# DLRM tower in raw Bass: the two left-over pair units and the dense features regrouped in the first top layer, with retimed steps

A Trainium2 kernel in raw Bass, reviewed for correctness before it was run.

## The reference

~~~python
import numpy as np
import jax
import jax.numpy as jnp
def _softmax(x, axis=-1):
    return jax.nn.softmax(x, axis=axis)
def _gelu(x):
    return jax.nn.gelu(x, approximate=True)
def _silu(x):
    return jax.nn.silu(x)
def _sigmoid(x):
    return jax.nn.sigmoid(x)
def _layernorm(x, axis=-1, eps=1e-05):
    m = jnp.mean(x, axis=axis, keepdims=True)
    v = jnp.var(x, axis=axis, keepdims=True)
    return (x - m) / jnp.sqrt(v + eps)
def _scatter_add(tgt, idx, src, axis=0):
    return tgt.at[idx].add(src)
def _segment_sum(src, seg, n):
    return jax.ops.segment_sum(src, seg, n)
kernel_name = 'mk_dlrm_tower_d1_rec_r8_ed173d'
def setup_inputs(seed: int=0):
    np.random.seed(seed)
    _w = jnp.asarray
    def _rec_inputs():
        import jax
        import jax.numpy as jnp
        _tk = jax.random.key(seed)
        dense_ctx = jax.random.normal(jax.random.fold_in(_tk, 190), (512, 16), jnp.float32)
        ids = jnp.stack([jax.random.randint(jax.random.fold_in(_tk, 200 + f), (512,), 0, v, jnp.int32) for f, v in enumerate([12500, 1000, 12500, 1000, 12500, 1000, 1250, 12500, 1250, 1000, 1250, 125000, 12500, 1250, 125000, 12500, 12500, 1000, 1250, 1000, 12500, 1000, 12500, 1000, 1000, 1250, 12500, 1250, 1250, 1000, 125000, 125000, 12500, 12500, 1250, 125000, 125000, 1250, 1000, 1250])], axis=1)
        tbl_0 = 0.05 * jax.random.normal(jax.random.fold_in(_tk, 500 + 0), (12500, 32), jnp.float32)
        tbl_1 = 0.05 * jax.random.normal(jax.random.fold_in(_tk, 500 + 1), (1000, 32), jnp.float32)
        tbl_2 = 0.05 * jax.random.normal(jax.random.fold_in(_tk, 500 + 2), (12500, 32), jnp.float32)
        tbl_3 = 0.05 * jax.random.normal(jax.random.fold_in(_tk, 500 + 3), (1000, 32), jnp.float32)
        tbl_4 = 0.05 * jax.random.normal(jax.random.fold_in(_tk, 500 + 4), (12500, 32), jnp.float32)
        tbl_5 = 0.05 * jax.random.normal(jax.random.fold_in(_tk, 500 + 5), (1000, 32), jnp.float32)
        tbl_6 = 0.05 * jax.random.normal(jax.random.fold_in(_tk, 500 + 6), (1250, 32), jnp.float32)
        tbl_7 = 0.05 * jax.random.normal(jax.random.fold_in(_tk, 500 + 7), (12500, 32), jnp.float32)
        tbl_8 = 0.05 * jax.random.normal(jax.random.fold_in(_tk, 500 + 8), (1250, 32), jnp.float32)
        tbl_9 = 0.05 * jax.random.normal(jax.random.fold_in(_tk, 500 + 9), (1000, 32), jnp.float32)
        tbl_10 = 0.05 * jax.random.normal(jax.random.fold_in(_tk, 500 + 10), (1250, 32), jnp.float32)
        tbl_11 = 0.05 * jax.random.normal(jax.random.fold_in(_tk, 500 + 11), (125000, 32), jnp.float32)
        tbl_12 = 0.05 * jax.random.normal(jax.random.fold_in(_tk, 500 + 12), (12500, 32), jnp.float32)
        tbl_13 = 0.05 * jax.random.normal(jax.random.fold_in(_tk, 500 + 13), (1250, 32), jnp.float32)
        tbl_14 = 0.05 * jax.random.normal(jax.random.fold_in(_tk, 500 + 14), (125000, 32), jnp.float32)
        tbl_15 = 0.05 * jax.random.normal(jax.random.fold_in(_tk, 500 + 15), (12500, 32), jnp.float32)
        tbl_16 = 0.05 * jax.random.normal(jax.random.fold_in(_tk, 500 + 16), (12500, 32), jnp.float32)
        tbl_17 = 0.05 * jax.random.normal(jax.random.fold_in(_tk, 500 + 17), (1000, 32), jnp.float32)
        tbl_18 = 0.05 * jax.random.normal(jax.random.fold_in(_tk, 500 + 18), (1250, 32), jnp.float32)
        tbl_19 = 0.05 * jax.random.normal(jax.random.fold_in(_tk, 500 + 19), (1000, 32), jnp.float32)
        tbl_20 = 0.05 * jax.random.normal(jax.random.fold_in(_tk, 500 + 20), (12500, 32), jnp.float32)
        tbl_21 = 0.05 * jax.random.normal(jax.random.fold_in(_tk, 500 + 21), (1000, 32), jnp.float32)
        tbl_22 = 0.05 * jax.random.normal(jax.random.fold_in(_tk, 500 + 22), (12500, 32), jnp.float32)
        tbl_23 = 0.05 * jax.random.normal(jax.random.fold_in(_tk, 500 + 23), (1000, 32), jnp.float32)
        tbl_24 = 0.05 * jax.random.normal(jax.random.fold_in(_tk, 500 + 24), (1000, 32), jnp.float32)
        tbl_25 = 0.05 * jax.random.normal(jax.random.fold_in(_tk, 500 + 25), (1250, 32), jnp.float32)
        tbl_26 = 0.05 * jax.random.normal(jax.random.fold_in(_tk, 500 + 26), (12500, 32), jnp.float32)
        tbl_27 = 0.05 * jax.random.normal(jax.random.fold_in(_tk, 500 + 27), (1250, 32), jnp.float32)
        tbl_28 = 0.05 * jax.random.normal(jax.random.fold_in(_tk, 500 + 28), (1250, 32), jnp.float32)
        tbl_29 = 0.05 * jax.random.normal(jax.random.fold_in(_tk, 500 + 29), (1000, 32), jnp.float32)
        tbl_30 = 0.05 * jax.random.normal(jax.random.fold_in(_tk, 500 + 30), (125000, 32), jnp.float32)
        tbl_31 = 0.05 * jax.random.normal(jax.random.fold_in(_tk, 500 + 31), (125000, 32), jnp.float32)
        tbl_32 = 0.05 * jax.random.normal(jax.random.fold_in(_tk, 500 + 32), (12500, 32), jnp.float32)
        tbl_33 = 0.05 * jax.random.normal(jax.random.fold_in(_tk, 500 + 33), (12500, 32), jnp.float32)
        tbl_34 = 0.05 * jax.random.normal(jax.random.fold_in(_tk, 500 + 34), (1250, 32), jnp.float32)
        tbl_35 = 0.05 * jax.random.normal(jax.random.fold_in(_tk, 500 + 35), (125000, 32), jnp.float32)
        tbl_36 = 0.05 * jax.random.normal(jax.random.fold_in(_tk, 500 + 36), (125000, 32), jnp.float32)
        tbl_37 = 0.05 * jax.random.normal(jax.random.fold_in(_tk, 500 + 37), (1250, 32), jnp.float32)
        tbl_38 = 0.05 * jax.random.normal(jax.random.fold_in(_tk, 500 + 38), (1000, 32), jnp.float32)
        tbl_39 = 0.05 * jax.random.normal(jax.random.fold_in(_tk, 500 + 39), (1250, 32), jnp.float32)
        _rk = jax.random.fold_in(_tk, 7)
        W_top1 = 0.0354441 * jax.random.normal(jax.random.fold_in(_tk, 801), (796, 512), jnp.float32)
        W_top2 = 0.0441942 * jax.random.normal(jax.random.fold_in(_tk, 802), (512, 256), jnp.float32)
        W_top3 = 0.0625 * jax.random.normal(jax.random.fold_in(_tk, 803), (256, 1), jnp.float32)
        b_top1 = jnp.zeros((512,), jnp.float32)
        b_top2 = jnp.zeros((256,), jnp.float32)
        return (dense_ctx, ids, tbl_0, tbl_1, tbl_2, tbl_3, tbl_4, tbl_5, tbl_6, tbl_7, tbl_8, tbl_9, tbl_10, tbl_11, tbl_12, tbl_13, tbl_14, tbl_15, tbl_16, tbl_17, tbl_18, tbl_19, tbl_20, tbl_21, tbl_22, tbl_23, tbl_24, tbl_25, tbl_26, tbl_27, tbl_28, tbl_29, tbl_30, tbl_31, tbl_32, tbl_33, tbl_34, tbl_35, tbl_36, tbl_37, tbl_38, tbl_39, W_top1, b_top1, W_top2, b_top2, W_top3)
    dense_ctx, ids, tbl_0, tbl_1, tbl_2, tbl_3, tbl_4, tbl_5, tbl_6, tbl_7, tbl_8, tbl_9, tbl_10, tbl_11, tbl_12, tbl_13, tbl_14, tbl_15, tbl_16, tbl_17, tbl_18, tbl_19, tbl_20, tbl_21, tbl_22, tbl_23, tbl_24, tbl_25, tbl_26, tbl_27, tbl_28, tbl_29, tbl_30, tbl_31, tbl_32, tbl_33, tbl_34, tbl_35, tbl_36, tbl_37, tbl_38, tbl_39, W_top1, b_top1, W_top2, b_top2, W_top3 = _rec_inputs()
    def _L0_rec_setup():
        import jax, jax.numpy as jnp
        import numpy as np
        NUM_FIELDS = 40
        EMBED_DIM = 32
        BATCH = 512
        NUM_PAIRS = NUM_FIELDS * (NUM_FIELDS - 1) // 2
        key = jax.random.key(seed)
        k1, k2 = jax.random.split(key)
        inputs = jax.random.normal(k1, (BATCH, NUM_FIELDS, EMBED_DIM), dtype=jnp.float32)
        std = (2.0 / (EMBED_DIM + EMBED_DIM)) ** 0.5
        bilinear_matrices = jax.random.normal(k2, (NUM_PAIRS, EMBED_DIM, EMBED_DIM), dtype=jnp.float32) * std
        return {'inputs': inputs, 'bilinear_matrices': bilinear_matrices}
    _L0_rec_all = _L0_rec_setup()
    _L0_rec_in = {k: v for k, v in _L0_rec_all.items() if k in ('bilinear_matrices',)}
    del _L0_rec_all
    return {'dense_ctx': dense_ctx, 'ids': ids, 'tbl_0': tbl_0, 'tbl_1': tbl_1, 'tbl_2': tbl_2, 'tbl_3': tbl_3, 'tbl_4': tbl_4, 'tbl_5': tbl_5, 'tbl_6': tbl_6, 'tbl_7': tbl_7, 'tbl_8': tbl_8, 'tbl_9': tbl_9, 'tbl_10': tbl_10, 'tbl_11': tbl_11, 'tbl_12': tbl_12, 'tbl_13': tbl_13, 'tbl_14': tbl_14, 'tbl_15': tbl_15, 'tbl_16': tbl_16, 'tbl_17': tbl_17, 'tbl_18': tbl_18, 'tbl_19': tbl_19, 'tbl_20': tbl_20, 'tbl_21': tbl_21, 'tbl_22': tbl_22, 'tbl_23': tbl_23, 'tbl_24': tbl_24, 'tbl_25': tbl_25, 'tbl_26': tbl_26, 'tbl_27': tbl_27, 'tbl_28': tbl_28, 'tbl_29': tbl_29, 'tbl_30': tbl_30, 'tbl_31': tbl_31, 'tbl_32': tbl_32, 'tbl_33': tbl_33, 'tbl_34': tbl_34, 'tbl_35': tbl_35, 'tbl_36': tbl_36, 'tbl_37': tbl_37, 'tbl_38': tbl_38, 'tbl_39': tbl_39, 'W_top1': W_top1, 'b_top1': b_top1, 'W_top2': W_top2, 'b_top2': b_top2, 'W_top3': W_top3, 'L0_rec_bilinear_matrices': _L0_rec_in['bilinear_matrices']}
def reference(dense_ctx, ids, tbl_0, tbl_1, tbl_2, tbl_3, tbl_4, tbl_5, tbl_6, tbl_7, tbl_8, tbl_9, tbl_10, tbl_11, tbl_12, tbl_13, tbl_14, tbl_15, tbl_16, tbl_17, tbl_18, tbl_19, tbl_20, tbl_21, tbl_22, tbl_23, tbl_24, tbl_25, tbl_26, tbl_27, tbl_28, tbl_29, tbl_30, tbl_31, tbl_32, tbl_33, tbl_34, tbl_35, tbl_36, tbl_37, tbl_38, tbl_39, W_top1, b_top1, W_top2, b_top2, W_top3, L0_rec_bilinear_matrices):
    import jax
    import jax.numpy as jnp
    def _L0_rec_ref(inputs, bilinear_matrices):
        import jax, jax.numpy as jnp
        import numpy as np
        NUM_FIELDS = 40
        EMBED_DIM = 32
        BATCH = 512
        NUM_PAIRS = NUM_FIELDS * (NUM_FIELDS - 1) // 2
        num_fields = inputs.shape[1]
        iidx, jidx = jnp.triu_indices(num_fields, k=1)
        xi = inputs[:, iidx, :]
        xj = inputs[:, jidx, :]
        out = jnp.einsum('bpd,pde,bpe->bp', xi, bilinear_matrices, xj)
        return out
    e = jnp.stack([tbl_0[ids[:, 0]], tbl_1[ids[:, 1]], tbl_2[ids[:, 2]], tbl_3[ids[:, 3]], tbl_4[ids[:, 4]], tbl_5[ids[:, 5]], tbl_6[ids[:, 6]], tbl_7[ids[:, 7]], tbl_8[ids[:, 8]], tbl_9[ids[:, 9]], tbl_10[ids[:, 10]], tbl_11[ids[:, 11]], tbl_12[ids[:, 12]], tbl_13[ids[:, 13]], tbl_14[ids[:, 14]], tbl_15[ids[:, 15]], tbl_16[ids[:, 16]], tbl_17[ids[:, 17]], tbl_18[ids[:, 18]], tbl_19[ids[:, 19]], tbl_20[ids[:, 20]], tbl_21[ids[:, 21]], tbl_22[ids[:, 22]], tbl_23[ids[:, 23]], tbl_24[ids[:, 24]], tbl_25[ids[:, 25]], tbl_26[ids[:, 26]], tbl_27[ids[:, 27]], tbl_28[ids[:, 28]], tbl_29[ids[:, 29]], tbl_30[ids[:, 30]], tbl_31[ids[:, 31]], tbl_32[ids[:, 32]], tbl_33[ids[:, 33]], tbl_34[ids[:, 34]], tbl_35[ids[:, 35]], tbl_36[ids[:, 36]], tbl_37[ids[:, 37]], tbl_38[ids[:, 38]], tbl_39[ids[:, 39]]], axis=1)
    z = _L0_rec_ref(e, L0_rec_bilinear_matrices)
    z = z.reshape(z.shape[0], -1)
    h = jnp.concatenate([z, dense_ctx], axis=1)
    h = jnp.maximum(h @ W_top1 + b_top1, 0.0)
    h = jnp.maximum(h @ W_top2 + b_top2, 0.0)
    y = h @ W_top3
    return y
_drawn_inputs = setup_inputs
def setup_inputs(seed=0):
    import zlib
    import numpy as np
    out = dict(_drawn_inputs(seed))
    spreads = {'b_top1': (0.0, 0.1), 'b_top2': (0.0, 0.1)}
    factors = {'tbl_0': 3.545,
     'tbl_1': 3.496,
     'tbl_2': 3.452,
     'tbl_3': 2.998,
     'tbl_4': 3.186,
     'tbl_5': 3.057,
     'tbl_6': 3.445,
     'tbl_7': 3.457,
     'tbl_8': 2.914,
     'tbl_9': 3.097,
     'tbl_10': 3.108,
     'tbl_11': 3.366,
     'tbl_12': 2.848,
     'tbl_13': 3.184,
     'tbl_14': 3.05,
     'tbl_15': 3.273,
     'tbl_16': 3.224,
     'tbl_17': 3.118,
     'tbl_18': 3.545,
     'tbl_19': 3.353,
     'tbl_20': 2.893,
     'tbl_21': 3.4,
     'tbl_22': 3.086,
     'tbl_23': 3.026,
     'tbl_24': 3.35,
     'tbl_25': 3.405,
     'tbl_26': 3.024,
     'tbl_27': 3.334,
     'tbl_28': 3.02,
     'tbl_29': 3.127,
     'tbl_30': 3.025,
     'tbl_31': 2.921,
     'tbl_32': 3.287,
     'tbl_33': 3.074,
     'tbl_34': 3.175,
     'tbl_35': 3.076,
     'tbl_36': 3.409,
     'tbl_37': 3.197,
     'tbl_38': 3.402,
     'tbl_39': 3.211}
    for name, (base, spread) in spreads.items():
        noise = np.random.default_rng([zlib.crc32(name.encode()), seed]).standard_normal(out[name].shape)
        drawn = base * np.exp(spread * noise) if base else spread * noise
        out[name] = jnp.asarray(drawn.astype(out[name].dtype))
    for name, factor in factors.items():
        out[name] = (out[name] * factor).astype(out[name].dtype)
    return out
~~~

## The kernel before

This version passed the check below.

~~~python
from contextlib import ExitStack
import numpy as np
import concourse.bass as bass
from concourse import mybir
F32 = mybir.dt.float32
I32 = mybir.dt.int32
I16 = mybir.dt.int16
U16 = mybir.dt.uint16
U8 = mybir.dt.uint8
BF16 = mybir.dt.bfloat16
ALU = mybir.AluOpType
ACT = mybir.ActivationFunctionType
P = 128
BATCH, FIELDS, DIM, DENSE = 512, 40, 32, 16
G = P // DIM
GROUPS = FIELDS // G
COUPLES = GROUPS // 2
UNITS = GROUPS * GROUPS // 2
PER_BLOCK = DIM // G
BLOCKS = -(-UNITS // PER_BLOCK)
N1, N2 = 512, 256
M1, M2 = N1 // P, N2 // P
FIELD = [
    [1, 3, 5, 9], [17, 19, 21, 23], [0, 2, 4, 7], [6, 8, 10, 13], [12, 15, 16, 20],
    [18, 25, 27, 28], [22, 26, 32, 33], [11, 14, 30, 31], [35, 36, 24, 29], [38, 34, 37, 39],
]
HOT_POS = [0, 1, 3, 5]
HOT_ROWS = [8, 8, 10, 10]
HOTS = len(HOT_POS)
MAX_ROWS = max(HOT_ROWS)
ROUND = [(o, r) for o in range(HOTS) for r in range(HOT_ROWS[o])]
GATHER_POS = [t for t in range(GROUPS) if t not in HOT_POS]
GATHERS = len(GATHER_POS)
CHUNKS = BATCH // DIM
UNIT = [(0, 0), (1, 1), (3, 0), (3, 1), (2, 0), (2, 1), (2, 2), (3, 3)] + [(5, u) for u in range(4)]
UNIT += [(4, u) for u in range(4)] + [(4, 4), (5, 5)]
for c in (3, 4):
    UNIT += [(t, u) for t in (2 * c, 2 * c + 1) for u in range(2 * c)] + [(2 * c, 2 * c), (2 * c + 1, 2 * c + 1)]
INNER_PLACE = [0, 1, 3, 2]
MIX_RING = 2
MIX = [(0, 0, P, True), (0, 0, DIM, False), (1, 0, 2 * DIM, False), (1, 2 * DIM, P, True),
       (2, 0, P, False), (2, 3 * DIM, P, True)]
Y_SLOTS = 3
PROD_UNITS = 4
LAG = 2
WARM = 24
HOT_RING = 4
OCTET_RING = 2
FIRST_HIGH = 4
SPLIT_PARTS = [2, 1, 1, 1]
SPLIT = [(o, part) for o in range(HOTS) for part in range(SPLIT_PARTS[o])]
PICK_BANK = [("t", "z"), (0, 1), (2, 3), (4, 5)]
MAT_CHUNKS = [2, 2, 4, 4, 6, 6, 8, 8, 10]
MAT0 = [sum(MAT_CHUNKS[:c]) for c in range(len(MAT_CHUNKS) + 1)]
SEL_COLS = DIM - G
PARTS = [(0, 3), (3, 5)]
LATE_BLOCK = PARTS[-1][1]
L1_STEP = [(i, m, b) for i in range(len(PARTS)) for m in range(M1) for b in range(*PARTS[i])]
LATE_SLOT = [(2 * UNITS - 3 + n) % Y_SLOTS for n in range(Y_SLOTS)]
LATE_BANK = [2 * LATE_SLOT[0], 2 * LATE_SLOT[0] + 1, 2 * LATE_SLOT[1], 2 * LATE_SLOT[1] + 1]
LATE_READ = [2 * UNITS - 2, 2 * UNITS - 2, 2 * UNITS - 1, 2 * UNITS - 1]
L2_BANK = [2 * LATE_SLOT[2], 2 * LATE_SLOT[2] + 1]
AFTER = {
    "split": [0, 0, 4, 8, 16],
    "l1": [18, 24, 26, 27, 28, 29, 30, 31, 32, 35, 37, 38, 43, 44, 45, 46, 47, 48, 49, 49],
    "turn": [0, 11, 18, 24, 32, 39],
    "early": [17, 17, 17, 17, 17, 17, 26, 26, 26, 26, 26, 26],
    "mix": [2, 3, 3, 4, 4, 4, 4, 4, 6, 6, 6, 7, 9, 9, 10, 13, 13, 15, 15, 15, 15, 16, 16, 16, 22, 23, 24, 24,
        24, 25, 25, 26, 26, 26, 27, 27, 35, 37, 38, 41, 42, 42, 42, 43, 45, 46, 47, 47],
}
def last_unit(b):
    return min((b + 1) * PER_BLOCK, UNITS) - 1
def schedule():
    steps = []
    for j in range(len(ROUND)):
        steps.append(("hot", j))
        steps += [("mix", n) for n, after in enumerate(AFTER["early"]) if after == j]
    for k in range(-1, UNITS + LAG):
        if 0 <= k < UNITS:
            steps.append(("unit", k))
        if k >= LAG:
            steps.append(("sum", k - LAG))
            b, r = divmod(k - LAG, PER_BLOCK)
            if k - LAG == last_unit(b):
                steps.append(("z", b))
        steps += [("l1", n) for n, after in enumerate(AFTER["l1"]) if after == k]
        steps += [("mix", len(AFTER["early"]) + n) for n, after in enumerate(AFTER["mix"]) if after == k]
    return steps
def vector_schedule():
    steps = [("hot", j) for j in range(len(ROUND))]
    for k in range(UNITS):
        steps += [("turn", g) for g, before in enumerate(AFTER["turn"]) if before == k]
        steps.append(("unit", k))
        steps += [("join", (i - 1) * M1 + m) for (i, m, b), after in zip(L1_STEP, AFTER["l1"])
                  if after == k and i > 0 and b == PARTS[i][1] - 1]
    return steps
def picked(o):
    return sum(HOT_ROWS[:o + 1]) - 1
def ends_bank(what, k):
    if what == "l1":
        return L1_STEP[k][2] == PARTS[L1_STEP[k][0]][1] - 1
    return what == "hot" and k in [picked(o) for o in range(HOTS)]
def bass_dlrm_tower(nc, ids, rows, hot_ids, numbers, hot_tables, dense, mats, w1, b1, w2, b2, w3, select, out):
    steps = schedule()
    fills = [s for s in steps if ends_bank(*s)]
    def read_by_vector(what, k):
        return what == "l1" and L1_STEP[k][0] > 0
    def outs(some):
        return sum(2 if what == "hot" else 1 for what, k in some if not read_by_vector(what, k))
    def bank_free(engine, k):
        before = fills[:fills.index(("l1", k))]
        if read_by_vector(*before[-1]):
            engine.wait_ge(joined, len([s for s in before if read_by_vector(*s)]))
        else:
            engine.wait_ge(t_out, outs(before))
    def x_there(engine, t):
        if t in HOT_POS:
            engine.wait_ge(t_out, 2 * HOT_POS.index(t) + 2)
        else:
            engine.wait_ge(turned, GATHER_POS.index(t) + 1)
    def mix_slot(g, s):
        return GROUPS + 3 * (g % (2 * MIX_RING)) + s if s < G - 1 else g ^ 1
    with ExitStack() as ctx:
        def sb(name, shape, dt=F32):
            return ctx.enter_context(nc.sbuf_tensor(name, shape, dt))
        def ps(name, shape, dt=F32):
            return ctx.enter_context(nc.psum_tensor(name, shape, dt))
        def sem(name):
            return ctx.enter_context(nc.semaphore(name))
        ids_sb = sb("ids_sb", [P, 2, GATHERS * CHUNKS], I32)
        row = sb("row", [P, GATHERS * CHUNKS], I32)
        x_rows = sb("x_rows", [P, GATHERS, CHUNKS, DIM])
        xt = sb("xt", [P, GROUPS + 3 * 2 * MIX_RING, BATCH])
        m_sb = sb("m_sb", [P, UNITS, P])
        prod = sb("prod", [P, PROD_UNITS, G, BATCH])
        z_t = sb("z_t", [P, BLOCKS, BATCH])
        y = sb("y", [P, P])
        w2_sb = sb("w2_sb", [P, M1, N2])
        w3_sb = sb("w3_sb", [P, M2, DIM])
        b1_sb = sb("b1_sb", [P, M1])
        b2_sb = sb("b2_sb", [P, M2])
        sel = sb("sel", [P, SEL_COLS + DIM])
        dense_sb = sb("dense_sb", [P, BATCH])
        hot_id = sb("hot_id", [P, HOTS, G * BATCH], I16)
        number = sb("number", [P, HOTS, MAX_ROWS])
        hot = sb("hot", [P, HOT_RING, G, BATCH], BF16)
        table = sb("table", [P, HOTS, G, MAX_ROWS * DIM])
        octet = sb("octet", [P, OCTET_RING, 2, G, MAX_ROWS * DIM], BF16)
        scratch = sb("scratch", [P, 1])
        layer_cols = hot_id[:].rearrange("p o c -> p (o c)").bitcast(F32)
        h1 = layer_cols[:, 0:M1 * BATCH].rearrange("p (m b) -> p m b", m=M1)
        h2 = layer_cols[:, M1 * BATCH:(M1 + M2) * BATCH].rearrange("p (c b) -> p c b", c=M2)
        weight_cols = table[:].rearrange("p o f c -> p (o f c)")
        w1_sb = weight_cols[:, 0:BLOCKS * N1].rearrange("p (b n) -> p b n", b=BLOCKS)
        def ones(j):
            return hot[:, j % HOT_RING, :, :]
        def halves(words, dtype):
            return words.bitcast(dtype).rearrange("p (c two) -> p c two", two=2)
        y_ps = ps("y_ps", [P, 2 * Y_SLOTS, BATCH])
        z_ps = ps("z_ps", [P, BATCH])
        t_ps = ps("t_ps", [P, BATCH])
        def pick_bank(o, n):
            bank = PICK_BANK[o][n]
            return {"t": t_ps, "z": z_ps}[bank][:] if bank in ("t", "z") else y_ps[:, bank, :]
        ids_in = sem("ids_in")
        cleared = sem("cleared")
        row_done = sem("row_done")
        number_in = sem("number_in")
        hot_id_in = [sem(f"hot_id_in{o}") for o in range(HOTS)]
        table_in = [sem(f"table_in{o}") for o in range(HOTS)]
        sel_in = sem("sel_in")
        dense_in = sem("dense_in")
        w1_in = sem("w1_in")
        head_in = sem("head_in")
        gathered = [sem(f"gathered{g}") for g in range(GATHERS)]
        mats_in = [sem(f"mats_in{c}") for c in range(len(MAT_CHUNKS))]
        split = sem("split")
        hot_done = sem("hot_done")
        hot_used = sem("hot_used")
        turned = sem("turned")
        mixed = sem("mixed")
        part_done = sem("part_done")
        joined = sem("joined")
        t_out = sem("t_out")
        y_done = sem("y_done")
        prod_done = sem("prod_done")
        sum_done = sem("sum_done")
        z_out = sem("z_out")
        z_last = sem("z_last")
        l1_done = sem("l1_done")
        l1_added = sem("l1_added")
        l1_out = sem("l1_out")
        l2_done = sem("l2_done")
        l2_out = sem("l2_out")
        l3_done = sem("l3_done")
        y_out = sem("y_out")
        stored = sem("stored")
        block = ctx.enter_context(nc.Block())
        @block.gpsimd
        def _(pool):
            pool.wait_ge(ids_in, 16)
            nc.gpsimd.tensor_tensor(row[:], ids_sb[:, 0, :], ids_sb[:, 1, :], ALU.add).then_inc(row_done, 1)
            pool.wait_ge(row_done, 1)
            for g in range(GATHERS):
                for c in range(CHUNKS):
                    n = g * CHUNKS + c
                    pool.indirect_dma_start(out=x_rows[:, g, c, :], out_offset=None, in_=rows,
                                            in_offset=bass.IndirectOffsetOnAxis(ap=row[:, n:n + 1], axis=0)
                                            ).then_inc(gathered[g], 16)
        @block.sync
        def _(sp):
            def load_mats(c):
                sp.dma_start(m_sb[:, MAT0[c]:MAT0[c + 1], :], mats[:, MAT0[c]:MAT0[c + 1], :]).then_inc(mats_in[c], 16)
            def load_hot_ids(o):
                sp.dma_start(hot_id[:, o, :], hot_ids[:, o, :]).then_inc(hot_id_in[o], 16)
            def load_tables(o):
                cols = slice(0, HOT_ROWS[o] * DIM)
                sp.dma_start(table[:, o, :, cols], hot_tables[:, o, :, cols]).then_inc(table_in[o], 16)
            sp.dma_start(ids_sb[:], ids).then_inc(ids_in, 16)
            for o in range(HOTS):
                load_hot_ids(o)
                load_tables(o)
            for c in range(4):
                load_mats(c)
            sp.dma_start(dense_sb[:], dense).then_inc(dense_in, 16)
            for c in range(4, len(MAT_CHUNKS)):
                load_mats(c)
            sp.dma_start(b1_sb[:], b1).then_inc(head_in, 16)
            sp.dma_start(b2_sb[:], b2).then_inc(head_in, 16)
            sp.dma_start(w3_sb[:], w3).then_inc(head_in, 16)
            sp.wait_ge(hot_used, picked(2) + 1)
            sp.dma_start(w1_sb[:], w1).then_inc(w1_in, 16)
            sp.dma_start(w2_sb[:], w2).then_inc(head_in, 16)
            sp.wait_ge(y_out, 1)
            sp.dma_start(out.rearrange("(q b) o -> q (b o)", q=G), y[0:P:DIM, :]).then_inc(stored, 16)
            sp.wait_ge(stored, 16)
        @block.scalar
        def _(act):
            act.dma_start(number[:], numbers).then_inc(number_in, 16)
            act.dma_start(sel[:], select).then_inc(sel_in, 16)
            act.wait_ge(cleared, 1)
            nc.scalar.activation(scratch[:], prod[:, 0, 0, 0:1], ACT.Copy)
            for what, k in steps:
                if what == "hot":
                    for n in [n for n, j in enumerate(AFTER["split"]) if j == k]:
                        o, part = SPLIT[n]
                        act.wait_ge(table_in[o], 16)
                        if o >= OCTET_RING:
                            act.wait_ge(hot_used, picked(o - OCTET_RING) + 1)
                        count = HOT_ROWS[o] * DIM // SPLIT_PARTS[o]
                        cols = slice(part * count, (part + 1) * count)
                        octets = table[:, o, :, cols].bitcast(U8).rearrange("p f (c four) -> p f c four", four=4)
                        nc.scalar.activation(octet[:, o % OCTET_RING, 0, :, cols], octets[:, :, :, 1], ACT.Copy,
                                             scale=256.0).then_inc(split, 1)
                        nc.scalar.activation(octet[:, o % OCTET_RING, 1, :, cols], octets[:, :, :, 0],
                                             ACT.Copy).then_inc(split, 1)
                if what == "hot" and ends_bank(what, k):
                    o = ROUND[k][0]
                    act.wait_ge(hot_used, k + 1)
                    words = xt[:, HOT_POS[o], :]
                    nc.scalar.activation(halves(words, BF16)[:, :, 1], pick_bank(o, 0), ACT.Copy).then_inc(t_out, 1)
                    nc.scalar.activation(halves(words, U16)[:, :, 0], pick_bank(o, 1), ACT.Copy).then_inc(t_out, 1)
                if what == "l1" and ends_bank(what, k) and L1_STEP[k][0] == 0:
                    m = L1_STEP[k][1]
                    if m == 0:
                        act.wait_ge(head_in, 16 * 4)
                    act.wait_ge(part_done, m + 1)
                    nc.scalar.activation(h1[:, m, :], t_ps[:], ACT.Identity, bias=b1_sb[:, m:m + 1]).then_inc(t_out, 1)
                if what == "mix":
                    g, n = divmod(k, len(MIX))
                    s, p0, p1, own = MIX[n]
                    if n == 0 and g >= 2 * MIX_RING:
                        act.wait_ge(prod_done, 2 * UNIT.index((g - 2 * MIX_RING, g - 2 * MIX_RING)) + 2)
                    if n == 0:
                        x_there(act, g)
                        x_there(act, g ^ 1)
                    if n in (1, 5):
                        act.wait_ge(mixed, k)
                    nc.scalar.activation(xt[p0:p1, mix_slot(g, s), :], xt[p0:p1, g if own else g ^ 1, :],
                                         ACT.Copy).then_inc(mixed, 1)
                if what == "z" and k < BLOCKS - 1:
                    act.wait_ge(sum_done, last_unit(k) + 1)
                    nc.scalar.activation(z_t[:, k, :], z_ps[:], ACT.Copy).then_inc(z_out, 1)
            for m in range(M1):
                act.wait_ge(l1_added, m + 1)
                nc.scalar.activation(h1[:, m, :], h1[:, m, :], ACT.Relu).then_inc(l1_out, 1)
            for c in range(M2):
                act.wait_ge(l2_done, c + 1)
                nc.scalar.activation(h2[:, c, :], y_ps[:, L2_BANK[c], :], ACT.Relu,
                                     bias=b2_sb[:, c:c + 1]).then_inc(l2_out, 1)
            act.wait_ge(l3_done, 1)
            nc.scalar.activation(y[:], t_ps[:, 0:P], ACT.Copy).then_inc(y_out, 1)
        @block.vector
        def _(dve):
            nc.vector.memset(prod[:, 0, 0, :], 0.0).then_inc(cleared, 1)
            dve.wait_ge(number_in, 16)
            for what, k in vector_schedule():
                if what == "hot":
                    o, r = ROUND[k]
                    if r == 0:
                        dve.wait_ge(hot_id_in[o], 16)
                    if k >= HOT_RING:
                        dve.wait_ge(hot_used, k - HOT_RING + 1)
                    nc.vector.tensor_scalar(ones(k).rearrange("p f b -> p (f b)"), hot_id[:, o, :],
                                            number[:, o, r:r + 1], None, ALU.is_equal).then_inc(hot_done, 1)
                if what == "turn":
                    t = GATHER_POS[k]
                    dve.wait_ge(gathered[k], 16 * CHUNKS)
                    nc.vector.transpose(xt[:, t, :], x_rows[:, k, :, :].rearrange("p c d -> p (c d)")).then_inc(turned, 1)
                if what == "join":
                    dve.wait_ge(part_done, M1 + k + 1)
                    if k >= M1:
                        dve.wait_ge(joined, k - M1 + 1)
                    nc.vector.tensor_tensor(h1[:, k % M1, :], t_ps[:], h1[:, k % M1, :], ALU.add).then_inc(joined, 1)
                if what == "unit":
                    t, u = UNIT[k]
                    if u != t and all(v == w or v != t for v, w in UNIT[:k]):
                        x_there(dve, t)
                    if u == t:
                        dve.wait_ge(mixed, len(MIX) * (t + 1))
                        x_there(dve, t ^ 1)
                        third = mix_slot(t, 2)
                        partners = [xt[:, mix_slot(t, 0):mix_slot(t, 0) + 2, :],
                                    xt[:, t ^ 1:third + 1:third - (t ^ 1), :]]
                    else:
                        partners = [xt[:, t, :].unsqueeze(1).to_broadcast([P, 2, BATCH])] * 2
                    for half in range(2):
                        slot = (2 * k + half) % Y_SLOTS
                        dve.wait_ge(y_done, 2 * k + half + 1)
                        if half == 0 and k >= PROD_UNITS:
                            dve.wait_ge(sum_done, k - PROD_UNITS + 1)
                        nc.vector.tensor_tensor(prod[:, k % PROD_UNITS, 2 * half:2 * half + 2, :],
                                                y_ps[:, 2 * slot:2 * slot + 2, :], partners[half],
                                                ALU.mult).then_inc(prod_done, 1)
            dve.wait_ge(dense_in, 16)
            dve.wait_ge(sum_done, UNITS)
            nc.vector.tensor_tensor(z_t[:, BLOCKS - 1, :], z_ps[:], dense_sb[:], ALU.add).then_inc(z_last, 1)
            dve.wait_ge(joined, M1 * (len(PARTS) - 1))
            for m in range(M1):
                dve.wait_ge(l1_done, m + 1)
                nc.vector.tensor_tensor(h1[:, m, :], y_ps[:, LATE_BANK[m], :], h1[:, m, :], ALU.add).then_inc(l1_added, 1)
        @block.tensor
        def _(pe):
            chunks_seen = 0
            def by_columns(bank, weights, columns, start, stop):
                for q in range(G):
                    last = nc.tensor.matmul(bank[q * DIM:(q + 1) * DIM, :], weights[:, q * DIM:(q + 1) * DIM], columns,
                                            start=start, stop=stop, skip_group_check=True)
                return last
            def late_blocks(parts):
                for m in parts:
                    pe.wait_ge(prod_done, LATE_READ[m])
                    for b in range(LATE_BLOCK, BLOCKS - 1):
                        pe.wait_ge(z_out, b + 1)
                        by_columns(y_ps[:, LATE_BANK[m], :], w1_sb[:, b, m * P:(m + 1) * P], z_t[:, b, :],
                                   b == LATE_BLOCK, False)
            def pick(k, piece):
                o, r = ROUND[k]
                bank = pick_bank(o, min(piece, 1))
                rows = slice(r * DIM, (r + 1) * DIM)
                for f in range(G):
                    if piece == 0:
                        weights = halves(table[:, o, f, rows], BF16)[:, :, 1]
                    else:
                        weights = octet[:, o % OCTET_RING, piece - 1, f, rows]
                    last = nc.tensor.matmul(bank[f * DIM:(f + 1) * DIM, :], weights, ones(k)[:, f, :],
                                            start=(r == 0 and piece < 2), stop=(r == HOT_ROWS[o] - 1 and piece != 1),
                                            skip_group_check=True)
                return last
            pe.wait_ge(cleared, 1)
            zeros = prod[:, 0, 0, :].bitcast(BF16)
            for _ in range(WARM):
                nc.tensor.matmul(y_ps[:, 0, :], zeros[:, BATCH:BATCH + P], zeros[:, 0:BATCH], start=True, stop=True)
            for what, k in steps:
                if what == "hot":
                    o, r = ROUND[k]
                    part = r * SPLIT_PARTS[o] // HOT_ROWS[o]
                    fresh = r * SPLIT_PARTS[o] % HOT_ROWS[o] == 0
                    if r == 0:
                        pe.wait_ge(table_in[o], 16)
                    if k == 0:
                        for ahead in range(FIRST_HIGH):
                            pe.wait_ge(hot_done, ahead + 1)
                            pick(ahead, 0)
                    elif k >= FIRST_HIGH:
                        pe.wait_ge(hot_done, k + 1)
                        pick(k, 0)
                    for n in (1, 2):
                        if fresh:
                            pe.wait_ge(split, 2 * SPLIT.index((o, part)) + n)
                        last = pick(k, n)
                    last.then_inc(hot_used, 1)
                if what == "l1":
                    i, m, b = L1_STEP[k]
                    first, end = PARTS[i]
                    if i == 0 and m == 0 and b == first:
                        pe.wait_ge(w1_in, 16)
                    if b == first:
                        bank_free(pe, k + end - first - 1)
                    pe.wait_ge(z_out, b + 1)
                    last = by_columns(t_ps[:], w1_sb[:, b, m * P:(m + 1) * P], z_t[:, b, :],
                                      b == first, b == end - 1)
                    if b == end - 1:
                        last.then_inc(part_done, 1)
                if what == "unit":
                    t, u = UNIT[k]
                    if MAT0[chunks_seen] <= k:
                        pe.wait_ge(mats_in[chunks_seen], 16)
                        chunks_seen += 1
                    if all(w != u for _, w in UNIT[:k]):
                        x_there(pe, u)
                    for s in range(G):
                        half = 2 * k + s // 2
                        slot = half % Y_SLOTS
                        place = INNER_PLACE[s] if t == u else s
                        if s % 2 == 0 and half < Y_SLOTS:
                            pe.wait_ge(t_out, 2 * half + 4)
                        elif s % 2 == 0:
                            pe.wait_ge(prod_done, half - Y_SLOTS + 1)
                        rows = slice(s * DIM, (s + 1) * DIM)
                        last = nc.tensor.matmul(y_ps[:, 2 * slot + place % 2, :], m_sb[rows, k, :], xt[rows, u, :],
                                                start=True, stop=True)
                        if s % 2 == 1:
                            last.then_inc(y_done, 1)
                if what == "sum":
                    b, r = divmod(k, PER_BLOCK)
                    first = r == 0
                    if k == 0:
                        pe.wait_ge(sel_in, 16)
                        pe.wait_ge(t_out, 2)
                    if r == 0 and b >= 1:
                        pe.wait_ge(z_out, b)
                    pe.wait_ge(prod_done, 2 * k + 2)
                    window = sel[:, SEL_COLS - G * r:SEL_COLS - G * r + DIM]
                    for s in range(G):
                        place = INNER_PLACE[s] if UNIT[k][0] == UNIT[k][1] else s
                        last = nc.tensor.matmul(z_ps[s * DIM:(s + 1) * DIM, :], window, prod[:, k % PROD_UNITS, place, :],
                                                start=first, stop=(k == last_unit(b)), skip_group_check=True)
                    last.then_inc(sum_done, 1)
                    if k == UNITS - 2:
                        late_blocks((0, 1))
            late_blocks((2, 3))
            pe.wait_ge(z_last, 1)
            for m in range(M1):
                by_columns(y_ps[:, LATE_BANK[m], :], w1_sb[:, BLOCKS - 1, m * P:(m + 1) * P],
                           z_t[:, BLOCKS - 1, :], False, True).then_inc(l1_done, 1)
            for m in range(M1):
                pe.wait_ge(l1_out, m + 1)
                for c in range(M2):
                    last = by_columns(y_ps[:, L2_BANK[c], :], w2_sb[:, m, c * P:(c + 1) * P], h1[:, m, :],
                                      m == 0, m == M1 - 1)
                    if m == M1 - 1:
                        last.then_inc(l2_done, 1)
            pe.wait_ge(joined, M1 * (len(PARTS) - 1))
            for c in range(M2):
                pe.wait_ge(l2_out, c + 1)
                for q in range(G):
                    last = nc.tensor.matmul(t_ps[q * DIM:(q + 1) * DIM, 0:P], w3_sb[:, c, :],
                                            h2[:, c, q * P:(q + 1) * P],
                                            start=(c == 0), stop=(c == M2 - 1), skip_group_check=True)
            last.then_inc(l3_done, 1)
def pair_index(i, j):
    return i * FIELDS - i * (i + 1) // 2 + j - i - 1
def kernel(**inputs):
    import concourse.bacc as bacc
    from concourse.bass_utils import run_bass_kernel_spmd
    a = {k: np.asarray(v) for k, v in inputs.items()}
    pairs = a["L0_rec_bilinear_matrices"]
    w_top1 = a["W_top1"]
    mats = np.zeros((G, DIM, UNITS, G, DIM), pairs.dtype)
    w1 = np.zeros((BLOCKS, P, N1), w_top1.dtype)
    for k, (t, u) in enumerate(UNIT):
        b, r = divmod(k, PER_BLOCK)
        for s in range(G):
            for jj in range(G):
                i, j = FIELD[u][s], FIELD[t][jj]
                if t == u and jj <= s:
                    j = FIELD[t ^ 1][jj]
                if t == u and jj == s and t % 2 == 1:
                    continue
                mats[s, :, k, jj, :] = pairs[pair_index(i, j)] if i < j else pairs[pair_index(j, i)].T
                w1[b, DIM * s + G * r + jj] = w_top1[pair_index(min(i, j), max(i, j))]
    dense = np.zeros((P, BATCH), a["dense_ctx"].dtype)
    for q in range(DENSE):
        w1[BLOCKS - 1, DIM * (q // G) + DIM - G + q % G] = w_top1[FIELDS * (FIELDS - 1) // 2 + q]
        dense[DIM * (q // G) + DIM - G + q % G] = a["dense_ctx"][:, q]
    select = np.zeros((P, SEL_COLS + DIM), np.float32)
    for p in range(P):
        select[p, SEL_COLS + p // DIM] = 1.0
    ids = np.ascontiguousarray(a["ids"])
    w3 = np.zeros((P, M2, DIM), a["W_top3"].dtype)
    w3[:, :, 0] = a["W_top3"].reshape(M2, P).T
    lower = ids.view(np.int16).reshape(BATCH, FIELDS, 2)[:, :, 0]
    gather_fields = [f for t in GATHER_POS for f in FIELD[t]]
    by_chunk = ids[:, gather_fields].reshape(CHUNKS, DIM, GATHERS, G)
    sizes = [len(a[f"tbl_{f}"]) for f in gather_fields]
    starts = np.array([sum(sizes[:n]) for n in range(len(sizes))], np.int32).reshape(GATHERS, G)
    first_rows = np.broadcast_to(starts.T[:, None, :, None], (G, DIM, GATHERS, CHUNKS))
    hot_fields = [f for p in HOT_POS for f in FIELD[p]]
    numbers = np.zeros((P, HOTS, MAX_ROWS), np.float32)
    for o in range(HOTS):
        n = HOT_ROWS[o]
        numbers[:, o, :n] = np.arange(P * n).reshape(P, n)
    hot_tables = np.zeros((P, HOTS, G, MAX_ROWS, DIM), np.float32)
    for o, t in enumerate(HOT_POS):
        for f in range(G):
            rows = a[f"tbl_{FIELD[t][f]}"]
            padded = np.zeros((P * HOT_ROWS[o], DIM), rows.dtype)
            padded[:len(rows)] = rows
            hot_tables[:, o, f, :HOT_ROWS[o]] = padded.reshape(P, HOT_ROWS[o], DIM)
    arrays = {
        "ids": np.stack([by_chunk.transpose(3, 1, 2, 0), first_rows]).reshape(2, P, GATHERS * CHUNKS).transpose(1, 0, 2),
        "rows": np.concatenate([a[f"tbl_{f}"] for f in gather_fields]),
        "hot_ids": np.broadcast_to(lower[:, hot_fields].T.reshape(1, HOTS, G * BATCH), (P, HOTS, G * BATCH)),
        "numbers": numbers,
        "hot_tables": hot_tables.reshape(P, HOTS, G, MAX_ROWS * DIM),
        "dense": dense,
        "mats": mats.reshape(P, UNITS, P),
        "w1": w1.transpose(1, 0, 2),
        "b1": a["b_top1"].reshape(M1, P).T,
        "w2": a["W_top2"].reshape(M1, P, N2).transpose(1, 0, 2),
        "b2": a["b_top2"].reshape(M2, P).T,
        "w3": w3,
        "select": select,
    }
    arrays = {k: np.ascontiguousarray(v) for k, v in arrays.items()}
    nc = bacc.Bacc("TRN2", target_bir_lowering=False, num_devices=1)
    dram = {k: nc.dram_tensor(k, v.shape, mybir.dt.from_np(v.dtype), kind="ExternalInput").ap() for k, v in arrays.items()}
    out = nc.dram_tensor("out", (BATCH, 1), F32, kind="ExternalOutput").ap()
    bass_dlrm_tower(nc, out=out, **dram)
    r = run_bass_kernel_spmd(nc, [arrays], core_ids=[0])
    return r.results[0]["out"]
~~~

## The change

Fifty pair units do not divide into blocks of eight, so the old kernel ended with a seventh, nearly empty block on the critical tail. The new version sums the first two units as a small block of their own. It copies their 32 useful rows into `left` four times, once per row strip, and multiplies each strip by a 32-row weight slice, one strip per quarter of the layer's outputs. The 16 dense features are written by DMA into z rows that odd diagonal units leave at zero, so the separate dense add on VectorE disappears. The `AFTER` tables are retimed to suit.

~~~diff
--- before.py
+++ after.py
@@ -16,9 +16,10 @@
 GROUPS = FIELDS // G
 COUPLES = GROUPS // 2
 UNITS = GROUPS * GROUPS // 2
 PER_BLOCK = DIM // G
-BLOCKS = -(-UNITS // PER_BLOCK)
+BLOCKS = UNITS // PER_BLOCK
+LEFT = UNITS - BLOCKS * PER_BLOCK
 N1, N2 = 512, 256
 M1, M2 = N1 // P, N2 // P
 FIELD = [
     [1, 3, 5, 9], [17, 19, 21, 23], [0, 2, 4, 7], [6, 8, 10, 13], [12, 15, 16, 20],
@@ -35,8 +36,9 @@
 UNIT = [(0, 0), (1, 1), (3, 0), (3, 1), (2, 0), (2, 1), (2, 2), (3, 3)] + [(5, u) for u in range(4)]
 UNIT += [(4, u) for u in range(4)] + [(4, 4), (5, 5)]
 for c in (3, 4):
     UNIT += [(t, u) for t in (2 * c, 2 * c + 1) for u in range(2 * c)] + [(2 * c, 2 * c), (2 * c + 1, 2 * c + 1)]
+DENSE_UNIT = [k for k in range(UNITS) if UNIT[k][0] == UNIT[k][1] and UNIT[k][0] % 2 == 1][:DENSE // G]
 INNER_PLACE = [0, 1, 3, 2]
 MIX_RING = 2
 MIX = [(0, 0, P, True), (0, 0, DIM, False), (1, 0, 2 * DIM, False), (1, 2 * DIM, P, True),
        (2, 0, P, False), (2, 3 * DIM, P, True)]
@@ -61,16 +63,20 @@
 LATE_READ = [2 * UNITS - 2, 2 * UNITS - 2, 2 * UNITS - 1, 2 * UNITS - 1]
 L2_BANK = [2 * LATE_SLOT[2], 2 * LATE_SLOT[2] + 1]
 AFTER = {
     "split": [0, 0, 4, 8, 16],
-    "l1": [18, 24, 26, 27, 28, 29, 30, 31, 32, 35, 37, 38, 43, 44, 45, 46, 47, 48, 49, 49],
-    "turn": [0, 11, 18, 24, 32, 39],
+    "l1": [18, 24, 28, 29, 30, 31, 32, 33, 34, 38, 39, 40, 41, 44, 45, 46, 47, 48, 51, 51],
+    "turn": [0, 10, 18, 24, 32, 40],
     "early": [17, 17, 17, 17, 17, 17, 26, 26, 26, 26, 26, 26],
-    "mix": [2, 3, 3, 4, 4, 4, 4, 4, 6, 6, 6, 7, 9, 9, 10, 13, 13, 15, 15, 15, 15, 16, 16, 16, 22, 23, 24, 24,
-        24, 25, 25, 26, 26, 26, 27, 27, 35, 37, 38, 41, 42, 42, 42, 43, 45, 46, 47, 47],
+    "mix": [-1, -1, 3, 4, 4, 7, 7, 7, 7, 9, 9, 10, 11, 11, 12, 13, 16, 16, 16, 16, 17, 17, 17, 18, 21, 23, 23,
+        23, 24, 24, 24, 24, 24, 24, 26, 28, 40, 41, 41, 46, 46, 46, 46, 46, 47, 48, 49, 50],
 }
+def z_place(k):
+    return (BLOCKS, k) if k < LEFT else divmod(k - LEFT, PER_BLOCK)
 def last_unit(b):
-    return min((b + 1) * PER_BLOCK, UNITS) - 1
+    return LEFT - 1 if b == BLOCKS else LEFT + (b + 1) * PER_BLOCK - 1
+def copied(b):
+    return 1 if b == BLOCKS else b + 2
 def schedule():
     steps = []
     for j in range(len(ROUND)):
         steps.append(("hot", j))
@@ -79,9 +85,9 @@
         if 0 <= k < UNITS:
             steps.append(("unit", k))
         if k >= LAG:
             steps.append(("sum", k - LAG))
-            b, r = divmod(k - LAG, PER_BLOCK)
+            b, r = z_place(k - LAG)
             if k - LAG == last_unit(b):
                 steps.append(("z", b))
         steps += [("l1", n) for n, after in enumerate(AFTER["l1"]) if after == k]
         steps += [("mix", len(AFTER["early"]) + n) for n, after in enumerate(AFTER["mix"]) if after == k]
@@ -92,8 +98,10 @@
         steps += [("turn", g) for g, before in enumerate(AFTER["turn"]) if before == k]
         steps.append(("unit", k))
         steps += [("join", (i - 1) * M1 + m) for (i, m, b), after in zip(L1_STEP, AFTER["l1"])
                   if after == k and i > 0 and b == PARTS[i][1] - 1]
+    steps += [("join", (i - 1) * M1 + m) for (i, m, b), after in zip(L1_STEP, AFTER["l1"])
+              if after >= UNITS and i > 0 and b == PARTS[i][1] - 1]
     return steps
 def picked(o):
     return sum(HOT_ROWS[:o + 1]) - 1
 def ends_bank(what, k):
@@ -132,16 +140,16 @@
         x_rows = sb("x_rows", [P, GATHERS, CHUNKS, DIM])
         xt = sb("xt", [P, GROUPS + 3 * 2 * MIX_RING, BATCH])
         m_sb = sb("m_sb", [P, UNITS, P])
         prod = sb("prod", [P, PROD_UNITS, G, BATCH])
-        z_t = sb("z_t", [P, BLOCKS, BATCH])
+        z_t = sb("z_t", [P, BLOCKS + 1, BATCH])
+        left = sb("left", [P, BATCH])
         y = sb("y", [P, P])
         w2_sb = sb("w2_sb", [P, M1, N2])
         w3_sb = sb("w3_sb", [P, M2, DIM])
         b1_sb = sb("b1_sb", [P, M1])
         b2_sb = sb("b2_sb", [P, M2])
         sel = sb("sel", [P, SEL_COLS + DIM])
-        dense_sb = sb("dense_sb", [P, BATCH])
         hot_id = sb("hot_id", [P, HOTS, G * BATCH], I16)
         number = sb("number", [P, HOTS, MAX_ROWS])
         hot = sb("hot", [P, HOT_RING, G, BATCH], BF16)
         table = sb("table", [P, HOTS, G, MAX_ROWS * DIM])
@@ -150,9 +158,11 @@
         layer_cols = hot_id[:].rearrange("p o c -> p (o c)").bitcast(F32)
         h1 = layer_cols[:, 0:M1 * BATCH].rearrange("p (m b) -> p m b", m=M1)
         h2 = layer_cols[:, M1 * BATCH:(M1 + M2) * BATCH].rearrange("p (c b) -> p c b", c=M2)
         weight_cols = table[:].rearrange("p o f c -> p (o f c)")
-        w1_sb = weight_cols[:, 0:BLOCKS * N1].rearrange("p (b n) -> p b n", b=BLOCKS)
+        w1_all = weight_cols[:, 0:BLOCKS * N1 + P]
+        w1_sb = w1_all[:, 0:BLOCKS * N1].rearrange("p (b n) -> p b n", b=BLOCKS)
+        w1_left = w1_all[:, BLOCKS * N1:]
         def ones(j):
             return hot[:, j % HOT_RING, :, :]
         def halves(words, dtype):
             return words.bitcast(dtype).rearrange("p (c two) -> p c two", two=2)
@@ -168,9 +178,10 @@
         number_in = sem("number_in")
         hot_id_in = [sem(f"hot_id_in{o}") for o in range(HOTS)]
         table_in = [sem(f"table_in{o}") for o in range(HOTS)]
         sel_in = sem("sel_in")
-        dense_in = sem("dense_in")
+        dense_in = [sem(f"dense_in{n}") for n in range(len(DENSE_UNIT))]
+        left_in = sem("left_in")
         w1_in = sem("w1_in")
         head_in = sem("head_in")
         gathered = [sem(f"gathered{g}") for g in range(GATHERS)]
         mats_in = [sem(f"mats_in{c}") for c in range(len(MAT_CHUNKS))]
@@ -185,9 +196,8 @@
         y_done = sem("y_done")
         prod_done = sem("prod_done")
         sum_done = sem("sum_done")
         z_out = sem("z_out")
-        z_last = sem("z_last")
         l1_done = sem("l1_done")
         l1_added = sem("l1_added")
         l1_out = sem("l1_out")
         l2_done = sem("l2_done")
@@ -221,17 +231,29 @@
                 load_hot_ids(o)
                 load_tables(o)
             for c in range(4):
                 load_mats(c)
-            sp.dma_start(dense_sb[:], dense).then_inc(dense_in, 16)
             for c in range(4, len(MAT_CHUNKS)):
                 load_mats(c)
             sp.dma_start(b1_sb[:], b1).then_inc(head_in, 16)
             sp.dma_start(b2_sb[:], b2).then_inc(head_in, 16)
             sp.dma_start(w3_sb[:], w3).then_inc(head_in, 16)
             sp.wait_ge(hot_used, picked(2) + 1)
-            sp.dma_start(w1_sb[:], w1).then_inc(w1_in, 16)
+            sp.dma_start(w1_all, w1).then_inc(w1_in, 16)
             sp.dma_start(w2_sb[:], w2).then_inc(head_in, 16)
+            for n, k in enumerate(DENSE_UNIT):
+                b, r = z_place(k)
+                first = G * r
+                sp.wait_ge(z_out, copied(b))
+                sp.dma_start(z_t[first:first + (G - 1) * (DIM + 1) + 1:DIM + 1, b, :],
+                             dense[:, n, :]).then_inc(dense_in[n], 16)
+                if b == BLOCKS:
+                    sp.wait_ge(dense_in[n], 16)
+                    rows = G * LEFT
+                    for q in range(G):
+                        for f in range(G):
+                            sp.dma_start(left[q * DIM + f * rows:q * DIM + (f + 1) * rows, :],
+                                         z_t[f * DIM:f * DIM + rows, b, :]).then_inc(left_in, 16)
             sp.wait_ge(y_out, 1)
             sp.dma_start(out.rearrange("(q b) o -> q (b o)", q=G), y[0:P:DIM, :]).then_inc(stored, 16)
             sp.wait_ge(stored, 16)
         @block.scalar
@@ -277,9 +299,9 @@
                     if n in (1, 5):
                         act.wait_ge(mixed, k)
                     nc.scalar.activation(xt[p0:p1, mix_slot(g, s), :], xt[p0:p1, g if own else g ^ 1, :],
                                          ACT.Copy).then_inc(mixed, 1)
-                if what == "z" and k < BLOCKS - 1:
+                if what == "z":
                     act.wait_ge(sum_done, last_unit(k) + 1)
                     nc.scalar.activation(z_t[:, k, :], z_ps[:], ACT.Copy).then_inc(z_out, 1)
             for m in range(M1):
                 act.wait_ge(l1_added, m + 1)
@@ -331,11 +353,8 @@
                             dve.wait_ge(sum_done, k - PROD_UNITS + 1)
                         nc.vector.tensor_tensor(prod[:, k % PROD_UNITS, 2 * half:2 * half + 2, :],
                                                 y_ps[:, 2 * slot:2 * slot + 2, :], partners[half],
                                                 ALU.mult).then_inc(prod_done, 1)
-            dve.wait_ge(dense_in, 16)
-            dve.wait_ge(sum_done, UNITS)
-            nc.vector.tensor_tensor(z_t[:, BLOCKS - 1, :], z_ps[:], dense_sb[:], ALU.add).then_inc(z_last, 1)
             dve.wait_ge(joined, M1 * (len(PARTS) - 1))
             for m in range(M1):
                 dve.wait_ge(l1_done, m + 1)
                 nc.vector.tensor_tensor(h1[:, m, :], y_ps[:, LATE_BANK[m], :], h1[:, m, :], ALU.add).then_inc(l1_added, 1)
@@ -346,15 +365,15 @@
                 for q in range(G):
                     last = nc.tensor.matmul(bank[q * DIM:(q + 1) * DIM, :], weights[:, q * DIM:(q + 1) * DIM], columns,
                                             start=start, stop=stop, skip_group_check=True)
                 return last
-            def late_blocks(parts):
-                for m in parts:
+            def left_block():
+                pe.wait_ge(left_in, 16 * G * G)
+                for m in range(M1):
                     pe.wait_ge(prod_done, LATE_READ[m])
-                    for b in range(LATE_BLOCK, BLOCKS - 1):
-                        pe.wait_ge(z_out, b + 1)
-                        by_columns(y_ps[:, LATE_BANK[m], :], w1_sb[:, b, m * P:(m + 1) * P], z_t[:, b, :],
-                                   b == LATE_BLOCK, False)
+                    rows = slice(m * DIM, (m + 1) * DIM)
+                    nc.tensor.matmul(y_ps[:, LATE_BANK[m], :], w1_left[rows, :], left[rows, :],
+                                     start=True, stop=False, skip_group_check=True)
             def pick(k, piece):
                 o, r = ROUND[k]
                 bank = pick_bank(o, min(piece, 1))
                 rows = slice(r * DIM, (r + 1) * DIM)
@@ -396,9 +415,11 @@
                     if i == 0 and m == 0 and b == first:
                         pe.wait_ge(w1_in, 16)
                     if b == first:
                         bank_free(pe, k + end - first - 1)
-                    pe.wait_ge(z_out, b + 1)
+                    pe.wait_ge(z_out, copied(b))
+                    for n in [n for n, u in enumerate(DENSE_UNIT) if z_place(u)[0] == b]:
+                        pe.wait_ge(dense_in[n], 16)
                     last = by_columns(t_ps[:], w1_sb[:, b, m * P:(m + 1) * P], z_t[:, b, :],
                                       b == first, b == end - 1)
                     if b == end - 1:
                         last.then_inc(part_done, 1)
@@ -422,26 +443,25 @@
                                                 start=True, stop=True)
                         if s % 2 == 1:
                             last.then_inc(y_done, 1)
                 if what == "sum":
-                    b, r = divmod(k, PER_BLOCK)
+                    b, r = z_place(k)
                     first = r == 0
                     if k == 0:
                         pe.wait_ge(sel_in, 16)
                         pe.wait_ge(t_out, 2)
-                    if r == 0 and b >= 1:
-                        pe.wait_ge(z_out, b)
+                    if first and k > 0:
+                        pe.wait_ge(z_out, copied(b) - 1)
                     pe.wait_ge(prod_done, 2 * k + 2)
                     window = sel[:, SEL_COLS - G * r:SEL_COLS - G * r + DIM]
                     for s in range(G):
                         place = INNER_PLACE[s] if UNIT[k][0] == UNIT[k][1] else s
                         last = nc.tensor.matmul(z_ps[s * DIM:(s + 1) * DIM, :], window, prod[:, k % PROD_UNITS, place, :],
                                                 start=first, stop=(k == last_unit(b)), skip_group_check=True)
                     last.then_inc(sum_done, 1)
                     if k == UNITS - 2:
-                        late_blocks((0, 1))
-            late_blocks((2, 3))
-            pe.wait_ge(z_last, 1)
+                        left_block()
+            pe.wait_ge(z_out, copied(BLOCKS - 1))
             for m in range(M1):
                 by_columns(y_ps[:, LATE_BANK[m], :], w1_sb[:, BLOCKS - 1, m * P:(m + 1) * P],
                            z_t[:, BLOCKS - 1, :], False, True).then_inc(l1_done, 1)
             for m in range(M1):
@@ -467,11 +487,11 @@
     a = {k: np.asarray(v) for k, v in inputs.items()}
     pairs = a["L0_rec_bilinear_matrices"]
     w_top1 = a["W_top1"]
     mats = np.zeros((G, DIM, UNITS, G, DIM), pairs.dtype)
-    w1 = np.zeros((BLOCKS, P, N1), w_top1.dtype)
+    w1 = np.zeros((BLOCKS + 1, P, N1), w_top1.dtype)
     for k, (t, u) in enumerate(UNIT):
-        b, r = divmod(k, PER_BLOCK)
+        b, r = z_place(k)
         for s in range(G):
             for jj in range(G):
                 i, j = FIELD[u][s], FIELD[t][jj]
                 if t == u and jj <= s:
@@ -479,12 +499,16 @@
                 if t == u and jj == s and t % 2 == 1:
                     continue
                 mats[s, :, k, jj, :] = pairs[pair_index(i, j)] if i < j else pairs[pair_index(j, i)].T
                 w1[b, DIM * s + G * r + jj] = w_top1[pair_index(min(i, j), max(i, j))]
-    dense = np.zeros((P, BATCH), a["dense_ctx"].dtype)
-    for q in range(DENSE):
-        w1[BLOCKS - 1, DIM * (q // G) + DIM - G + q % G] = w_top1[FIELDS * (FIELDS - 1) // 2 + q]
-        dense[DIM * (q // G) + DIM - G + q % G] = a["dense_ctx"][:, q]
+    for n, k in enumerate(DENSE_UNIT):
+        b, r = z_place(k)
+        for s in range(G):
+            w1[b, DIM * s + G * r + s] = w_top1[FIELDS * (FIELDS - 1) // 2 + G * n + s]
+    dense = a["dense_ctx"].T.reshape(len(DENSE_UNIT), G, BATCH).transpose(1, 0, 2)
+    rows = G * LEFT
+    w1_left = np.concatenate([w1[BLOCKS, DIM * s:DIM * s + rows] for s in range(G)])
+    w1_left = w1_left.reshape(DIM, M1, P).transpose(1, 0, 2).reshape(P, P)
     select = np.zeros((P, SEL_COLS + DIM), np.float32)
     for p in range(P):
         select[p, SEL_COLS + p // DIM] = 1.0
     ids = np.ascontiguousarray(a["ids"])
@@ -515,9 +539,9 @@
         "numbers": numbers,
         "hot_tables": hot_tables.reshape(P, HOTS, G, MAX_ROWS * DIM),
         "dense": dense,
         "mats": mats.reshape(P, UNITS, P),
-        "w1": w1.transpose(1, 0, 2),
+        "w1": np.concatenate([w1[:BLOCKS].transpose(1, 0, 2).reshape(P, BLOCKS * N1), w1_left], axis=1),
         "b1": a["b_top1"].reshape(M1, P).T,
         "w2": a["W_top2"].reshape(M1, P, N2).transpose(1, 0, 2),
         "b2": a["b_top2"].reshape(M2, P).T,
         "w3": w3,
~~~

## The check

The check is the build for the chip, then a run in the instruction-level simulator with its race detector on. The run must end, and the outputs must be finite and agree with the reference within bounds. The ways it can end:

A. it passes
B. a data race: two accesses to the same memory (SBUF, PSUM or DRAM) that nothing orders, a PSUM bank conflict among them
C. a semaphore race: a wait that different increments can meet, or an increment or clear that is not ordered with a wait and can change what the wait sees
D. deadlock or hang: instructions wait on each other for ever, whether the build finds the cycle, the simulator stops, or the run times out
E. NaN or inf turns up in an output or on the way
F. wrong values: finite, but they differ from the reference by more than the check allows
G. a read of memory that was never written or still holds another tile's data, or an access out of bounds
H. the build refuses the kernel: no space, an operand or instruction that the hardware rules do not allow, or a check of the builder such as low-precision accumulation
I. the chip stops the program with an error

## The review, before the run

Numbers used: `BLOCKS` = 6, `LEFT` = 2. Units 0 and 1 go to block 6, and units 2–9, 10–17, …, 42–49 go to blocks 0–5. `DENSE_UNIT` = [1, 7, 17, 31], at places (6,1), (0,5), (1,7), (3,5).

**z order and `z_ps`.** `last_unit` gives 1, 9, 17, 25, 33, 41, 49, so ScalarE copies blocks 6, 0, …, 5 and `z_out` reaches 1 to 7. `copied` gives 1 for block 6 and b+2 otherwise, which matches. Each new block's first sum waits `copied(b) - 1`, so `z_ps` is never restarted before its copy. Block 6 starts after `t_out` ≥ 2, as before.

**Dense rows.** The slice gives partitions 4r + 33s, and for r = 7 it ends exactly at 128. Those rows get no pair weight, because the odd diagonal skips `jj == s`. Host weight `780 + 4n + s` matches `dense[s, n]`. The DMA follows the ScalarE copy through `sp.wait_ge(z_out, copied(b))`. PE waits `dense_in[n]` for blocks 0, 1 and 3. Block 6 is waited on by the issuing queue before it is copied.

**`left`.** Sixteen DMAs of 8 rows cover all 128 partitions. PE waits for the whole total, 256, so no partial count can satisfy it; `gathered` already uses the same total. Row q·32 + f·8 + x holds z row 32f + x. `w1_left` stacks its rows in the same s, x order, then splits them by output quarter.

**PSUM for the tail.** `LATE_BANK` = [2, 3, 4, 5]. Banks 2 and 3 were last read for half 97 (`prod_done` 98), and banks 4 and 5 for half 98 (99). `LATE_READ` says exactly that. The strip matmul has `start=True` over all 128 partitions of its bank, and the four later column matmuls accumulate. The Trainium skill's PSUM page supports this: the start clears the bank on every quadrant written, and no other start touches those banks in between. Each strip writes a different bank.

**Layer-1 joins.** Parts end at steps 44, 46, 48 and 51. The last is beyond the unit loop, and the added list in `vector_schedule` (`after >= UNITS`) emits it, so `joined` reaches 4. PE asks for 1, 2 and 3 before reusing `t_ps`, then 4 before layer 3.

**Deadlock over the retimed tables.** `mix` still has 48 entries.
- The last mixes of groups 2 to 5 come at steps 7, 10, 16 and 18, before any ScalarE wait that needs units 6, 7, 16 or 17. Copies z0 and z1 come at 11 and 19.
- Group 6 starts at step 21 and waits for `turned` 4, which VectorE does before unit 24. Up to there PE needs only `z_out` 3, given at step 19.
- Group 7 ends at step 28 after `part_done` 1, which does not depend on unit 31.
- Group 8 waits for `turned` 6, done before unit 40.
- Group 9 ends at step 50, before z5 at 51, so unit 49 can run. `left_block` then gets `prod_done` 99.
- The sync queue's `z_out` waits come after all matrix and weight loads.

**Memory.** `w1_all` is 3200 columns, ending inside table 2. `hot_used` ≥ 26 frees tables 0 to 2, and table 3 starts at column 3840. `z_t` keeps seven slots, and `left` replaces `dense_sb` byte for byte.

**Dropped waits.** VectorE no longer waits `sum_done` 50. It needs `l1_done`, which PE raises after `z_out` 7. Layer-2 banks 0 and 1 are free because the last sum waited `prod_done` 100.

**Mix ring.** Overwrites still wait for the diagonal unit four groups back.

**Numerics.** Everything new is fp32.

Least trust goes to the SBUF destination with a partition step of 33. The kernel already stores from `y[0:P:DIM, :]`, a stepped dim 0, and the new pattern also steps partitions only in dim 0. The retimed `AFTER` tables come next, and they closed above.

A 91%, B 2%, C 1%, D 2%, E 0.5%, F 1.5%, G 0.5%, H 1%, I 0.5%

Forecast: A

## The result

The version passed the check. It also gave the right result on a Trainium2 chip.

## Why

**The order of the z blocks.** Units 0 and 1 now form block 6, so blocks finish in the order 6, 0, 1, 2, 3, 4, 5. `copied(b)` returns 1 for block 6 and b + 2 otherwise, which is the count `z_out` holds once that block is copied. TensorE reads a block after `pe.wait_ge(z_out, copied(b))`. For every z block after the first, it restarts `z_ps` only after `pe.wait_ge(z_out, copied(b) - 1)`. For blocks 0 to 5 the old counts would be one short in the new order: restarting on the old count there, TensorE could have overwritten `z_ps` before the block in it was copied. For the layer-1 reads of blocks 0 to 4, the restart wait of the following block stands earlier in TensorE's list and already covers the copy.

**Dense rows inside z.** Three writers or readers meet on these rows. ScalarE copies the whole block, and the sync queue waits `sp.wait_ge(z_out, copied(b))` before the DMA writes over four rows. TensorE then waits `pe.wait_ge(dense_in[n], 16)` for blocks 0, 1 and 3, which hold units 7, 17 and 31. The rows are free because the host skips `jj == s` on odd diagonals, and `w1[b, DIM * s + G * r + s]` puts the dense weight on the same row. The destination partitions are 4r + 33s, and for r = 7 the slice ends at exactly 128.

**The sixteen copies into `left`.** They read block 6 after one row set was written by an earlier DMA on the same queue. The line `sp.wait_ge(dense_in[n], 16)` orders the two. The Trainium skill's page "DMA: Bandwidth & Descriptors" says that a shared queue does not order a read behind an earlier write, so dropping that line would leave the dense rows open to a stale read. All sixteen share `left_in`, and TensorE waits for the full 16 · 16 = 256. A smaller count could not tell which strip had landed.

**PSUM in the tail.** Slots 1 and 2 give banks 2, 3, 4 and 5. Their last VectorE reads before the strips are halves 97 and 98, so `LATE_READ` of 98, 98, 99, 99 is exact. Each 32-row strip starts its own bank across 128 output partitions. The last block then adds with `start=False`. `pe.wait_ge(z_out, copied(BLOCKS - 1))` follows the last sum's copy, and that sum is issued after the strips.

**The late join.** The last layer-1 step now sits at 51, past the unit loop, which ends at 49. The added `after >= UNITS` list emits join 3. Without it only three joins would exist. VectorE, later in its own code, would wait at `dve.wait_ge(joined, M1 * (len(PARTS) - 1))` for a fourth increment that only VectorE issues.

**Retimed mixes.** Group 9 ends at step 50, before ScalarE waits for the last sum at step 51. Were its last mix placed at 51, `z` would come first in that step. ScalarE would wait there for unit 49, while VectorE's unit 49 needs `mixed` 60 from the mix further down ScalarE's list. TensorE would stand in `left_block`, before the last sum, waiting for `prod_done` 99.

None of these slips was run. The pass does not show how close the timing came, nor whether the new tables make the kernel faster. It also does not show which waits are redundant.

## On a chip

A simulator pass leaves open whether hardware honours the DMA destination that steps 33 partitions and the PSUM start issued by a 32-row matmul over all four quadrants. The chip run gave the right result, which supports both for this input. The PSUM rule rests on the skill's PSUM page, the ordering on the code, and nothing shown measures speed.

## The review in hindsight

The forecast was right. What decided it was working out the block order with numbers: "`z_out` reaches 1 to 7. `copied` gives 1 for block 6 and b+2 otherwise, which matches." Every reader of `z_t` and every restart of `z_ps` from one z block to the next hangs on that line. The check of the join emitted past the unit loop closed the likeliest hang.

The deadlock walk has small gaps. It names the copies of z0 and z1 but not the copy of block 6 at step 3, which stands in ScalarE's list before group 2's mixes end at step 7. It is harmless because units 0 and 1 need only the twelve early mixes. It also covers only `part_done` 1 among ScalarE's first-part evacuations, though those at steps 31, 34 and 40 wait on TensorE as well. The last comes just before group 8's first mix. These need z blocks 0 to 2 and the dense rows, all available by then, so the conclusion stands.

The place named as least trusted, the partition step of 33, held in the simulator and on the chip.

## What to carry to other kernels

When blocks are renumbered so that they finish in a different order, recompute every wait that used the block index as a count, both for readers of the copy and for reuse of the accumulator. When steps are retimed, walk each engine's list with the order inside one step, and check that steps pushed past the main loop are still emitted on every engine. When several DMAs in flight together share a semaphore, wait only for the full total, and put a completion wait between a DMA that writes rows and the DMA that reads them.
